# A change to a kernel

A Trainium2 kernel in raw Bass. Each change is traced through the code before it is run; then its result is given, and at the end why.

## The inputs

From the reference program:

~~~python
kernel_name = 'mk_prb_d1_jaxref_r4_4b6281'
~~~

The reference program's inputs, by name, type and shape:

~~~text
L0_attn_hidden_states: float32 [1, 2048, 512]
L0_attn_in_proj_w: float32 [2048, 512]
L0_attn_conv_w: float32 [1024, 4]
L0_attn_conv_b: float32 [1024]
L0_attn_x_proj_w: float32 [64, 1024]
L0_attn_dt_proj_w: float32 [1024, 32]
L0_attn_dt_proj_b: float32 [1024]
L0_attn_A: float32 [1024, 16]
L0_attn_D: float32 [1024]
L0_attn_out_proj_w: float32 [512, 1024]
L0_ffn_gate_w: float32 [64, 512]
L0_ffn_w_gate: float32 [64, 512, 352]
L0_ffn_w_up: float32 [64, 512, 352]
L0_ffn_w_down: float32 [64, 352, 512]
L0_ffn_sw_gate: float32 [512, 704]
L0_ffn_sw_up: float32 [512, 704]
L0_ffn_sw_down: float32 [704, 512]
~~~

## The kernel

This version passes the check below. Parts that the changes do not touch are left out, as marked.

~~~python
from contextlib import ExitStack
import concourse.bass as bass
from concourse import mybir
F32 = mybir.dt.float32
I32 = mybir.dt.int32
U32 = mybir.dt.uint32
F32R = mybir.dt.float32r
ALU = mybir.AluOpType
ACT = mybir.ActivationFunctionType
AX = mybir.AxisListType.X
P = 128
T, H = 2048, 512
KH = H // P
CH = 512
NCH = T // CH
TJ = CH // P
DI, NS, RANK, TAPS = 1024, 16, 32, 4
ND = DI // P
STEPS = NCH * ND
E, TOPK, CAP, I = 64, 6, 64, 352
NP = E // 2
ISH = 704
NI = (ISH + P - 1) // P
ITAIL = ISH - (NI - 1) * P
IK = [(0, 128), (128, 128), (256, 96)]
XS = H + E
ROWS = T + CAP
GS = 2
NG = NS // GS
EPS = 1e-5
HD = P // 2
NB = 4
DB = P // NB
NM = NS // NB
JD = 4
BTC = JD * NS
GATHER_AT, SCATTER_AT = 0, 4
DT_AT, GATE_AT, HH_AT = 1, 3, 5
WEIGHT_AT, SOFTPLUS_AT, SILU_AT, DT_COPY_AT, DIAG_AT = 2, 3, 4, 5, 6
X_LO_AT, X_HI_AT = 4, 5
NBUF = 4
assert NP == STEPS
def stage1(nc, io, keep):
    with ExitStack() as ctx:
        def sb(name, shape, dt=F32):
            return ctx.enter_context(nc.sbuf_tensor(name, shape, dt))
        def ps(name, shape):
            return ctx.enter_context(nc.psum_tensor(name, shape, F32))
        def sem(name):
            return ctx.enter_context(nc.semaphore(name))
# ... lines 51 to 54 left out
        xp = [sb(f"xT_parts_{n}", [P, 2, KH, CH], F32R) for n in ("hi", "lo")]
        dtr0, dtx = keep["dtr0"], keep["dtx"]
        xnT = dtr0
# ... lines 58 to 76 left out
        with ExitStack() as own:
            eioi = own.enter_context(nc.sbuf_tensor("expert_iota_i", [P, TJ, E], I32))
# ... lines 79 to 88 left out
        V = sb("rank_candidates", [E, CAP + CH])
# ... lines 90 to 99 left out
        pT = ps("p_xT", [P, KH, CH])
# ... lines 101 to 106 left out
        pL_scatter = pIn[1][:, 0:NP]
        s_x, s_w = sem("x_loaded"), sem("weights_loaded")
        s_const, s_ident = sem("constants_set"), sem("identity_set")
        s_var, s_rstd, s_xn = sem("var_ready"), sem("rstd_ready"), sem("xn_ready")
        s_xT, s_xnT = sem("xT_in_psum"), sem("xnT_ready")
        s_lps, s_lT, s_lg = sem("logitsT_in_psum"), sem("logitsT_ready"), sem("logits_in_psum")
        s_sh, s_ex, s_sc = sem("shift_ready"), sem("exp_ready"), sem("scores_ready")
        s_val, s_vps, s_V, s_list = sem("rank_ready"), sem("rankT_in_psum"), sem("rankT_ready"), sem("chunk_searched")
        s_in, s_acc, s_conv, s_xt = sem("in_proj_in_psum"), sem("conv_first_tap"), sem("conv_done"), sem("conv_out_ready")
        s_sps, s_ssm = sem("ssm_in_psum"), sem("ssm_ready")
        s_xns, s_xts, s_bcs = sem("xn_stored"), sem("xt_stored"), sem("bc_stored")
        s_whi, s_wlo, s_xhi, s_xlo = (sem(f"{n}_in_ready") for n in ("w_hi", "w_lo", "x_hi", "x_lo"))
        s_win = [sem(f"w_in_loaded{n}") for n in range(3)]
        s_zps, s_sz, s_szs = sem("gate_in_psum"), sem("silu_gate_ready"), [sem(f"silu_gate_stored{b}") for b in range(2)]
        s_z, s_zd = sem("zeros_set"), sem("zeros_stored")
        s_dve, s_halo = sem("vector_chain"), sem("halo_moved")
        s_dt0ps, s_z0, s_dt0, s_spread = sem("first_dt_in_psum"), sem("first_softplus_parts"), sem("first_dt_ready"), sem("first_dt_spread")
        s_lid, s_lps2, s_idx = sem("lists_ready"), sem("lists_in_psum"), sem("lists_stored")
        s_xTs, s_btps, s_bt = sem("xnT_stored"), sem("BT_in_psum"), sem("BT_ready")
        order = [("x", 0), ("x", 1)]
        for d in range(2, ND):
            order += [("x", d)] + ([("gate", d - 2)] if d - 2 < ND // 2 else [])
        order += [("gate", d) for d in range(ND // 2, ND)]
        w_cut = (0, ND // 2, ND + ND // 2, 2 * ND)
        RSTD_AT, RANKS_TURN, X_TURN, SEARCHES, PER_CHUNK = 12, 12, 12, CAP // 16, (T // P) // (NCH - 1)
        bank = {tile: n % 2 for n, tile in enumerate(order)}
        XT_CUT = 5
        xt_v = io["xt_d"][0:STEPS].rearrange("(c d) p t -> c p d t", d=ND)
        xn_v = io["xn_d"][0:T, :].rearrange("(c j p) h -> c p j h", p=P, j=TJ)
        block = ctx.enter_context(nc.Block())
        @block.sync
        def _(sp):
            def load_x(c):
                if c > 0:
                    sp.wait_ge(s_x, 16 * c)
                sp.dma_start(x[:, TJ * c:TJ * c + TJ, :], io["x"][c * CH:(c + 1) * CH, :].rearrange("(j p) h -> p j h", p=P)).then_inc(s_x, 16)
            load_x(0)
            sp.dma_start(wgate[:, :, :], io["w_router"]).then_inc(s_w, 16)
            sp.dma_start(wxp[:, :, :], io["w_x_proj"]).then_inc(s_w, 16)
            sp.dma_start(cw[:, :, :], io["conv_w"]).then_inc(s_w, 16)
            sp.dma_start(cb[:, :], io["conv_b"]).then_inc(s_w, 16)
            for n in range(3):
                sp.dma_start(win[:, w_cut[n]:w_cut[n + 1], :], io["w_in"][:, w_cut[n]:w_cut[n + 1], :]).then_inc(s_win[n], 16)
            for c in range(1, NCH):
                load_x(c)
            sp.wait_ge(s_z, 1)
            sp.dma_start(io["xn_d"][T:ROWS, :], zero[0:CAP, :]).then_inc(s_zd, 16)
            def clear_sums(n):
                rows = slice(n * P, (n + 1) * P)
                for a in range(2):
                    sp.dma_start(io["moe"][a * ROWS:(a + 1) * ROWS, :][rows, :], zero[:, 0:H]).then_inc(s_zd, 16)
            def store_gates(c, tiles):
                for d in tiles:
                    sp.wait_ge(s_sz, ND * c + d + 1)
                    sp.dma_start(io["sz_d"][ND * c + d], sz[:, d % 2, :]).then_inc(s_szs[d % 2], 16)
            for c in range(NCH):
                sp.wait_ge(s_xnT, c + 1)
                sp.dma_start(io["xnT_d"][c], xnT[:, :, :]).then_inc(s_xTs, 16)
                store_gates(c, range(1))
                sp.wait_ge(s_sc, c + 1)
                sp.dma_start(xn_v[c], xs[:, :, :]).then_inc(s_xns, 16)
                store_gates(c, range(1, ND // 2))
                if c == NCH - 1:
# ... lines 170 to 173 left out
                    sp.wait_ge(s_lps, NCH)
                    sp.wait_ge(s_xlo, NCH)
                    for b in range(NB):
                        for p in range(NB):
                            sp.dma_start(dtr0[DB * p:DB * p + DB, b, :], zl0[DB * b:DB * b + DB, :]).then_inc(s_spread, 16)
                for h in range(2):
# ... lines 180 to 185 left out
                    own = slice(0, XT_CUT) if h == 0 else slice(XT_CUT, ND)
                    sp.wait_ge(s_xt, ND * c + own.stop)
                    sp.dma_start(xt_v[c][:, own, :], xt[:, own, :]).then_inc(s_xts, 16)
                sp.wait_ge(s_ssm, c + 1)
                for h in range(2):
                    own = slice(c * CH + h * CH // 2, c * CH + (h + 1) * CH // 2)
                    sp.dma_start(io["ts_d"][c][:, h * CH // 2:(h + 1) * CH // 2], ssm[E * h:E * h + RANK, :]).then_inc(s_bcs, 16)
                    sp.dma_start(io["bc_d"][:, own], ssm[E * h + RANK:E * h + E, :]).then_inc(s_bcs, 16)
                if c == NCH - 1:
                    sp.wait_ge(s_val, NCH)
# ... lines 196 to 219 left out
        def _(pool):
            pool.memset(zero[:, :], 0.0).then_inc(s_z, 1)
            pool.memset(ident[:, :], 0.0).then_inc(s_ident, 1)
            pool.memset(mhalf[:, :], -0.5).then_inc(s_const, 1)
            pool.wait_ge(s_ident, 1)
            pool.affine_select(out=ident[:, :], in_=ident[:, :], compare_op=ALU.not_equal, fill=1.0, base=0,
                               pattern=[[-1, P]], channel_multiplier=1).then_inc(s_ident, 1)
            pool.iota(eioi[:, :, :], [[0, TJ], [1, E]], base=0, channel_multiplier=0).then_inc(s_const, 1)
            pool.iota(tioi[:, :], [[-P, NCH * TJ]], base=T, channel_multiplier=-1).then_inc(s_const, 1)
            pool.iota(sioi[:, :], [[1, CAP]], base=0, channel_multiplier=0).then_inc(s_const, 1)
            pool.memset(BT[:, NCH * BTC:], 0.0).then_inc(keep["s_sel"], 1)
            pool.wait_ge(s_const, 1)
            pool.wait_ge(s_ident, 2)
            def rstds(c):
                pool.wait_ge(s_var, c + 1)
                pool.tensor_tensor(rstd[:, :], vare[:, :], mhalf[:, :], ALU.pow).then_inc(s_rstd, 1)
            def w_lo(c, n):
                half, d = order[n]
                tile = d if half == "x" else ND + d
                pool.wait_ge(s_whi, 2 * ND * c + (n + 1))
                pool.tensor_tensor(wp[1][:, n % 2, :], win[:, tile, :], wp[0][:, n % 2, :], ALU.subtract).then_inc(s_wlo, 1)
            def x_lo(c):
                pool.wait_ge(s_xhi, c + 1)
                pool.tensor_tensor(xp[1][:, c % 2, :, :], xnT[:, :, :], xp[0][:, c % 2, :, :], ALU.subtract).then_inc(s_xlo, 1)
            def first_diagonals(k):
                pool.wait_ge(s_bt, 1)
                pool.wait_ge(s_xn, 2 * TJ)
                pool.tensor_tensor(diag[:, k, :].rearrange("p (a r) -> p a r", a=ND), sel[:, :].unsqueeze(1).to_broadcast([P, ND, HD]),
                                   BT[:, k * ND:k * ND + ND].unsqueeze(2).to_broadcast([P, ND, HD]), ALU.mult).then_inc(keep["s_diag"], 1)
            def first_dt():
                pool.wait_ge(s_z0, 4)
                pool.tensor_tensor(zl0, r0, zl0, ALU.add).then_inc(s_dt0, 1)
                pool.wait_ge(tile_in.s_xa, 32)
                pool.wait_ge(s_dt0, 1)
                by_row = "p (i j r) -> p i j r"
                pool.tensor_tensor(dtx[:, :].rearrange("p (j i r) -> p i j r", i=2, j=JD), zl0.rearrange(by_row, i=2, j=JD),
                                   tile_in.xa[:, 0, :].rearrange(by_row, i=2, j=JD), ALU.mult).then_inc(s_dt0, 1)
            rstds(0)
            pool.tensor_tensor(sel[:, :], ident[:, 0:P // 2], ident[:, P // 2:P], ALU.add).then_inc(keep["s_sel"], 1)
            pool.wait_ge(keep["s_sel"], 2)
            pool.tensor_tensor(sel4[:, :], sel[:, 0:DB], sel[:, DB:HD], ALU.add).then_inc(keep["s_sel"], 1)
            for c in range(NCH):
                for n in range(2 * ND):
                    w_lo(c, n)
                    if c < NCH - 1 and n == RSTD_AT:
                        rstds(c + 1)
                    if c == NCH - 1 and n == 1:
                        first_dt()
                    if c == NCH - 1 and 2 <= n < 2 + ND:
                        first_diagonals(n - 2)
                if c < NCH - 1:
                    x_lo(c + 1)
            pool.wait_ge(s_zd, 16 * (1 + 2 * T // P))
            for a in range(2):
                pool.dma_start(io["moe"][a * ROWS + T:(a + 1) * ROWS, :], io["moe"][a * ROWS:a * ROWS + CAP, :]).then_inc(keep["s_sc"], 16)
                pool.wait_ge(keep["s_sc"], 16 * a + 16)
        @block.vector
        def _(dve):
            dve.memset(xr[:, :, CH:CH + TAPS - 1], 0.0).then_inc(s_conv, ND)
            dve.memset(V[:, :], 0.0).then_inc(s_dve, 1)
            dve.wait_ge(s_const, 4)
            dve.tensor_copy(eio[:, :, :], eioi[:, :, :]).then_inc(s_dve, 1)
            dve.tensor_copy(tio[:, :], tioi[:, :]).then_inc(s_dve, 1)
            dve.tensor_copy(sio[:, :], sioi[:, :]).then_inc(s_dve, 1)
            done = [4]
            def chain(ins):
                done[0] += 1
                return ins.then_inc(s_dve, 1)
            def settled():
                dve.wait_ge(s_dve, done[0])
            def ln_stats(c):
                dve.wait_ge(s_x, 16 * c + 16)
                for j in range(TJ):
                    chain(dve.bn_stats(stats[:, j, :], x[:, c * TJ + j, :]))
                settled()
                for j in range(TJ):
                    chain(dve.bn_aggr(mv[:, j, :], stats[:, j, :]))
                settled()
                dve.tensor_scalar(vare[:, :], mv[:, :, 1], EPS, None, ALU.add).then_inc(s_var, 1)
            def ln_norm(c):
                dve.wait_ge(s_rstd, c + 1)
                if c > 0:
                    dve.wait_ge(s_xns, 16 * c)
                for j in range(TJ):
                    dve.tensor_scalar(xs[:, j, 0:H], x[:, c * TJ + j, :],
                                      mv[:, j, 0:1], rstd[:, j:j + 1], ALU.subtract, ALU.mult).then_inc(s_xn, 1)
            def conv(c, d):
                for k in range(TAPS - 1):
                    if k == 0:
                        dve.wait_ge(s_acc, ND * c + d + 1)
                    else:
                        settled()
                    ins = dve.scalar_tensor_tensor(xt[:, d, :], xr[:, d, k:k + CH], cw[:, d, k:k + 1],
                                                   xt[:, d, :], ALU.mult, ALU.add)
                    ins.then_inc(s_conv, 1) if k == TAPS - 2 else chain(ins)
            def softmax_shift(c):
                dve.wait_ge(s_lg, 2 * c + 2)
                chain(dve.tensor_reduce(mx[:, :], lg, AX, ALU.max))
                settled()
                dve.tensor_tensor(sh[:, :, :], lg, mx[:, :].unsqueeze(2).to_broadcast([P, TJ, E]), ALU.subtract).then_inc(s_sh, 1)
            def scores(c):
                dve.wait_ge(s_ex, c + 1)
# ... lines 322 to 334 left out
            def ranks(c):
                settled()
                for k in range(TOPK):
                    chain(dve.tensor_tensor(eq[:, k, :].rearrange("p (j e) -> p j e", j=TJ), eio[:, :, :],
                                            ixf[:, :, k:k + 1].to_broadcast([P, TJ, E]), ALU.is_equal))
                settled()
                chain(dve.tensor_reduce(chosen[:, :, :].rearrange("p j e -> p (j e)"),
                                        eq[:, :, :].rearrange("p k n -> p n k"), AX, ALU.add))
                settled()
                dve.tensor_tensor(val[:, :, :], chosen[:, :, :],
                                  tio[:, c * TJ:c * TJ + TJ].unsqueeze(2).to_broadcast([P, TJ, E]), ALU.mult).then_inc(s_val, 1)
            def search(c, part):
                if part == 0:
                    dve.wait_ge(s_V, c + 1)
                for r in (2 * part, 2 * part + 1):
                    settled()
                    chain(dve.max(lst[:, 8 * r:8 * r + 8], V[:, :]))
                    settled()
                    if r < CAP // 8 - 1:
                        chain(dve.match_replace(V[:, :], lst[:, 8 * r:8 * r + 8], V[:, :], -1.0))
                if part == SEARCHES - 1 and c < NCH - 1:
                    settled()
                    dve.tensor_copy(V[:, 0:CAP], lst[:, :]).then_inc(s_list, 1)
            settled()
            ln_stats(0)
            ln_norm(0)
            dve.wait_ge(s_xhi, 1)
            dve.tensor_tensor(xp[1][:, 0, :, :], xnT[:, :, :], xp[0][:, 0, :, :], ALU.subtract).then_inc(s_xlo, 1)
            for c in range(NCH):
                last = c == NCH - 1
                if c > 0:
                    for part in range(SEARCHES):
                        search(c - 1, part)
                conv(c, 0)
                softmax_shift(c)
                conv(c, 1)
                conv(c, 2)
                scores(c)
                if last:
                    ranks(c)
# ... lines 375 to 409 left out
        def _(act):
            act.wait_ge(s_w, 64)
            def w_hi(c, n):
                c, n = (c, n) if n < 2 * ND else (c + 1, n - 2 * ND)
                if c == NCH:
                    return
                half, d = order[n]
                tile = d if half == "x" else ND + d
                if c == 0:
                    act.wait_ge(s_win[sum(tile >= w_cut[m] for m in (1, 2))], 16)
                act.activation(wp[0][:, n % 2, :], win[:, tile, :], ACT.Copy).then_inc(s_whi, 1)
            def take_xT(c):
                act.wait_ge(s_xT, c + 1)
                if c > 0:
                    act.wait_ge(s_xTs, 16 * c)
                act.activation(xnT[:, :, :], pT[:, :, :], ACT.Copy).then_inc(s_xnT, 1)
                act.activation(xp[0][:, c % 2, :, :], pT[:, :, :], ACT.Copy).then_inc(s_xhi, 1)
            def first_tap(c, d):
                act.wait_ge(s_in, ND * c + (d + 1))
                w_hi(c, order.index(("x", d)) + 2)
                act.activation(xr[:, d, TAPS - 1:], pIn[bank["x", d]][:, :], ACT.Copy)
                act.activation(xt[:, d, :], pIn[bank["x", d]][:, :], ACT.Identity, bias=cb[:, d:d + 1],
                               scale=cw[:, d, TAPS - 1:TAPS]).then_inc(s_acc, 1)
            def silu(c, d):
                act.wait_ge(s_conv, ND * c + (ND + d + 1))
                act.activation(xt[:, d, :], xt[:, d, :], ACT.Silu).then_inc(s_xt, 1)
            def silu_gate(c, d):
                act.wait_ge(s_zps, ND * c + (d + 1))
                w_hi(c, order.index(("gate", d)) + 2)
                if ND * c + d >= 2:
                    act.wait_ge(s_szs[d % 2], 8 * ND * c + 16 * (d // 2))
                act.activation(sz[:, d % 2, :], pIn[bank["gate", d]][:, :], ACT.Silu).then_inc(s_sz, 1)
            def take_V(c):
                act.wait_ge(s_vps, c + 1)
                if c > 0:
                    act.wait_ge(s_list, c)
                act.activation(V[:, CAP:], pV, ACT.Copy).then_inc(s_V, 1)
            def take_BT(c):
                act.wait_ge(s_btps, c + 1)
                act.activation(BT[:, c * BTC:c * BTC + BTC].rearrange("p (j n) -> p j n", j=JD),
                               pT[:, 0, 0:JD * E].rearrange("p (j e) -> p j e", j=JD)[:, :, RANK:RANK + NS], ACT.Copy).then_inc(s_bt, 1)
            def first_softplus():
                act.wait_ge(s_dt0ps, 1)
                act.wait_ge(keep["s_par"], 48)
                b = keep["dt_b"][:, 0:1]
                act.activation(zl0, pT[:, 1, :], ACT.Abs, bias=b).then_inc(s_z0, 1)
                act.activation(r0, pT[:, 1, :], ACT.Relu, bias=b).then_inc(s_z0, 1)
                act.wait_ge(s_z0, 2)
                act.activation(zl0, zl0, ACT.Exp, scale=-1.0).then_inc(s_z0, 1)
                act.wait_ge(s_z0, 3)
                act.activation(zl0, zl0, ACT.Ln, bias=1.0).then_inc(s_z0, 1)
            w_hi(0, 0)
            w_hi(0, 1)
            take_xT(0)
            for c in range(NCH):
                act.wait_ge(s_conv, ND * c + ND)
                act.activation(xr[:, :, 0:TAPS - 1], xr[:, :, CH:CH + TAPS - 1], ACT.Copy).then_inc(s_halo, 1)
                act.wait_ge(s_halo, c + 1)
                if c > 0:
                    act.wait_ge(s_xts, 32 * c)
                first_tap(c, 0)
                act.wait_ge(s_lps, c + 1)
                act.activation(lT[:, :], pL[:, 0:CH // 2], ACT.Copy).then_inc(s_lT, 1)
                first_tap(c, 1)
                if c > 0:
                    take_BT(c - 1)
# ... lines 476 to 506 left out
                if c > 0:
                    act.wait_ge(s_bcs, 64 * c)
                act.activation(ssm[:, :], pL[:, 0:CH // 2], ACT.Copy).then_inc(s_ssm, 1)
                if c == NCH - 2:
                    first_softplus()
            take_BT(NCH - 1)
        @block.tensor
        def _(pe):
            pe.wait_ge(s_ident, 2)
            def turn_x(c):
                if c > 0:
                    pe.wait_ge(s_xhi, c)
                if c > 1:
                    pe.wait_ge(s_bt, c - 1)
                for j in range(TJ):
                    pe.wait_ge(s_xn, TJ * c + (j + 1))
                    for k in range(KH):
                        ins = pe.transpose(pT[:, k, j * P:(j + 1) * P], xs[:, j, k * P:(k + 1) * P], ident[:, :])
                ins.then_inc(s_xT, 1)
            def token_halves(c, w, src, kinds, s_each, s_done):
                for k in range(kinds):
                    if s_each is not None:
                        pe.wait_ge(s_each, kinds * c + (k + 1))
                    for h in range(2):
                        ins = pe.matmul(pL[E * h:E * h + E, 0:CH // 2], w[:, k, :], src[:, k, h * CH // 2:(h + 1) * CH // 2],
                                        start=k == 0, stop=k == kinds - 1, skip_group_check=True)
                ins.then_inc(s_done, 1)
            def in_proj(c, n):
                half, d = order[n]
                if 2 * ND * c + n >= 2:
                    was, e = order[n - 2]
                    pe.wait_ge(s_sz if was == "gate" else s_acc, ND * (c if n >= 2 else c - 1) + (e + 1))
                pe.wait_ge(s_wlo, 2 * ND * c + (n + 1))
                parts = [(p, q, k) for p, q in ((1, 0), (0, 1), (0, 0)) for k in range(KH)]
                for at, (p, q, k) in enumerate(parts):
                    ins = pe.matmul(pIn[n % 2][:, :], wp[p][:, n % 2, k * P:(k + 1) * P], xp[q][:, c % 2, k, :],
                                    start=at == 0, stop=at == len(parts) - 1)
                ins.then_inc(s_in if half == "x" else s_zps, 1)
            def turn_BC(c):
                pe.wait_ge(s_ssm, c + 1)
                if c < NCH - 1:
                    pe.wait_ge(s_xhi, c + 2)
                for j in range(JD):
                    for h in range(2):
                        r = slice(E * h, E * h + E)
                        ins = pe.matmul(pT[r, 0, j * E:j * E + E], ssm[r, j * HD:j * HD + HD], ident[r, r],
                                        start=True, stop=True)
                ins.then_inc(s_btps, 1)
            def turn_logits(c):
                pe.wait_ge(s_lT, c + 1)
                if c > 0:
                    pe.wait_ge(s_V, c)
                for j in range(TJ):
                    r = slice(E * (j // 2), E * (j // 2) + E)
                    ins = pe.transpose(lg[:, j, :], lT[r, (j % 2) * P:(j % 2 + 1) * P], ident[r, r])
                    if j % 2 == 1:
                        ins.then_inc(s_lg, 1)
                        pe.wait_ge(s_lg, 2 * c + j // 2 + 1)
            def turn_ranks(c):
                pe.wait_ge(s_val, c + 1)
                for j in range(TJ):
                    ins = pe.transpose(pV[:, j * P:(j + 1) * P], val[:, j, :], ident[:, :])
                ins.then_inc(s_vps, 1)
            turn_x(0)
            pe.wait_ge(s_w, 64)
            for c in range(NCH):
                pe.wait_ge(s_xlo, c + 1)
                in_proj(c, 0)
                pe.wait_ge(s_xnT, c + 1)
                if c > 0:
                    pe.wait_ge(s_ssm, c)
                token_halves(c, wgate, xnT, KH, None, s_lps)
                in_proj(c, 1)
                if c > 0:
                    turn_BC(c - 1)
                turn_logits(c)
                for n in range(2, 2 * ND):
                    if n == X_TURN and c < NCH - 1:
                        turn_x(c + 1)
# ... lines 586 to 591 left out
                if c == NCH - 2:
                    pe.wait_ge(tile_in.s_wdt, 32)
                    pe.wait_ge(s_xhi, NCH)
                    pe.matmul(pT[:, 1, :], tile_in.wdt[:, :], tile_in.ts[:, :], start=True, stop=True).then_inc(s_dt0ps, 1)
            turn_BC(NCH - 1)
            pe.wait_ge(s_sz, ND * NCH)
# ... lines 598 to 600 left out
def stages2and3(nc, io, keep):
    with ExitStack() as ctx:
        def sb(name, shape, dt=F32):
            return ctx.enter_context(nc.sbuf_tensor(name, shape, dt))
        def ps(name, shape):
            return ctx.enter_context(nc.psum_tensor(name, shape, F32))
        def sem(name):
            return ctx.enter_context(nc.semaphore(name))
# ... lines 609 to 621 left out
        with ExitStack() as own:
            dtr1 = own.enter_context(nc.sbuf_tensor("dt_blocks_odd", [P, NB, CH], F32))
            dA = own.enter_context(nc.sbuf_tensor("dA", [P, NBUF, GS, CH], F32))
# ... lines 625 to 650 left out
        s_xTps, s_xT, s_gps, s_ups, s_sg, s_hh, s_hTps, s_hT, s_yps, s_yo = (
            sem("tokensT_in_psum"), sem("tokensT_ready"),
            sem("expert_g_in_psum"), sem("expert_u_in_psum"), sem("sigmoid_g_ready"), sem("h_ready"), sem("hT_in_psum"), sem("hT_ready"),
            sem("expert_y_in_psum"), sem("expert_y_ready"))
        s_past = sem("wait_passed2")
        s_sz, s_xD, s_g, s_c0 = sem("silu_gate_loaded"), sem("x_times_D_ready"), sem("gated_ready"), sem("buffers_cleared")
        CLEARED = 7
        shared = [w[:, :, :, :].rearrange("p a k i -> p (a k i)").rearrange("p (k i) -> p k i", i=ISH) for w in (wg, wu)]
        xT = xc = keep["C"]
        xp = [keep["x_parts"][:, KH * n:KH * n + KH, :] for n in range(2)]
# ... lines 661 to 669 left out
        NK = ND + NI
        def at_rows(m):
            return slice(P - ITAIL, P) if m == NI - 1 else slice(0, P)
        tiles = [(gc[:, d, :], wo[:, d, :]) for d in range(ND)] + [(hs[at_rows(m), m, :], swd[at_rows(m), m, :]) for m in range(NI)]
        def w_parts(part, m, a):
            if m == NI - 1:
                return wparts[m % 2][:, 2 * part, :, ITAIL * a:ITAIL * a + ITAIL]
            return wparts[m % 2][:, 2 * part + a, :, :]
        def k_parts(part, k, a):
            return kparts[at_rows(k - ND), 4 * part + 2 * (k % 2) + a, :]
# ... lines 680 to 682 left out
        s_xhi, s_xlo = sem("x_hi_ready"), sem("x_lo_ready")
# ... lines 684 to 693 left out
        def _(sp):
            sp.sem_inc(s_gst, 32)
            sp.sem_inc(s_sz, 16)
            def load_wd(i):
                for m, (at, k) in enumerate(IK):
                    sp.dma_start(wd[0:k, :, m, :], io["w_down"][i][:, at:at + k, :].rearrange("a p h -> p a h")).then_inc(s_wd, 16)
            def spread_dt(n):
                sp.wait_ge(s_dtc, n + 1)
                for b in range(NB):
                    for p in range(NB):
                        sp.dma_start(dtr[n % 2][DB * p:DB * p + DB, b, :], dts[DB * b:DB * b + DB, :]).then_inc(s_dtr[b], 16)
# ... lines 705 to 760 left out
            def residual_inputs(c):
                sp.wait_ge(s_base, c + 1)
                sp.wait_ge(s_res, TJ * c + 1)
                sp.wait_ge(s_xlo, KH * c + KH)
                sp.dma_start(xc[:, TJ * c:TJ * c + TJ, :], x_v[c]).then_inc(s_xc, 16)
                sp.dma_start(ma, ma_v[c]).then_inc(s_xc, 16)
                sp.dma_start(mb, mb_v[c]).then_inc(s_xc, 16)
            def store_out(c):
                for j in range(TJ):
                    sp.wait_ge(s_res, TJ * c + (j + 2))
                    sp.dma_start(out_v[c][j], res[:, j % 2, :]).then_inc(s_st[j % 2], 16)
# ... lines 772 to 781 left out
        def _(pool):
            def gather_rows(n, u):
                pool.tensor_copy(gi[:, u:u + 1], gidx[:, n:n + 1] if isinstance(n, int) else gidx[:, bass.ds(n, 1)]).then_inc(s_gi, 1)
            def gather(n, u):
                pool.wait_ge(s_gi, n + 1)
                pool.sem_inc(s_past, 1)
                pool.indirect_dma_start(xg[:, :], None, io["xn_d"],
                                        bass.IndirectOffsetOnAxis(ap=gi[:, u:u + 1].bitcast(U32), axis=0)).then_inc(s_xg, 16)
            def scatter_rows(n, u):
                pool.wait_ge(s_sc, 16 * n + 16)
                pool.tensor_copy(si[:, u:u + 1], sidx[:, n - 1:n] if isinstance(n, int) else sidx[:, bass.ds(n - 1, 1)]).then_inc(s_si, 1)
            def scatter(n, u):
                pool.wait_ge(s_yo, n + 1)
                pool.wait_ge(s_sc, 16 * n + 32)
                pool.wait_ge(s_si, n + 1)
                pool.sem_inc(s_past, 1)
                pool.indirect_dma_start(io["moe"], bass.IndirectOffsetOnAxis(ap=si[:, u:u + 1].bitcast(U32), axis=0),
                                        yo[:, u, :], None, compute_op=ALU.add).then_inc(s_sc, 16)
            gather_rows(0, 0)
            gather(0, 0)
            for t in (hh[:, :], wsc[:, :], sz):
                pool.memset(t, 0.0).then_inc(s_c0, 1)
            pool.iota(si[:, :], [[0, 2]], base=T, channel_multiplier=1).then_inc(s_si, 1)
            with pool.Fori(0, NCH // 2) as cc:
                for cp in range(2):
                    c = 2 * cc + cp
                    with pool.Fori(0, ND // 2) as j:
                        for u in range(2):
                            i = ND * c + (2 * j + u)
                            pool.wait_ge(s_C, 32 * ND * c + 32 * ND)
                            for g in range(NG):
                                m, b, q = g // NB, g % NB, g % NBUF
                                if g == GATHER_AT:
                                    gather_rows(i + 1, 1 - u)
                                if g == SCATTER_AT:
                                    scatter_rows(i + 1, 1 - u)
                                pool.wait_ge(s_sum, 2 * i + (m + 1))
                                pool.wait_ge(s_scan, NG * i + (g + 5))
                                pool.tensor_tensor(hc[m][:, b, :, :], hb[:, q, :, :],
                                                   Cb[:, NM * cp + GS * m:NM * cp + GS * m + GS, :], ALU.mult).then_inc(s_hc, 1)
                                if g == GATHER_AT:
                                    pool.wait_ge(s_xT, i + 1)
                                    gather(i + 1, 1 - u)
                                if g == SCATTER_AT:
                                    scatter(i, u)
            scatter(STEPS, 0)
            scatter_rows(STEPS + 1, 1)
            scatter(STEPS + 1, 1)
            pool.sem_inc(s_base, 1)
            with pool.Fori(0, NCH) as c:
                pool.wait_ge(s_xc, 48 * c + 48)
                pool.wait_ge(s_gu, NI * c + 1)
                for j in range(TJ):
                    pool.tensor_tensor(ma[:, j, :], ma[:, j, :], mb[:, j, :], ALU.add).then_inc(s_p1, 1)
                for j in range(TJ):
                    pool.wait_ge(s_p1, TJ * c + (j + 1))
                    own = xc[:, bass.ds(TJ * c + j, 1), :].rearrange("p a h -> p (a h)")
                    ins = pool.tensor_tensor(own, own, ma[:, j, :], ALU.add)
                ins.then_inc(s_base, 1)
        @block.vector
        def _(dve):
# ... lines 843 to 846 left out
            def next_dt(n):
                dve.wait_ge(s_zl, n + 1)
                dve.tensor_tensor(pM[:, :], pM[:, :], zl, ALU.add).then_inc(s_dt, 1)
            def next_dtx(n, u):
                dve.wait_ge(s_xa, 16 * n + 16)
                dve.wait_ge(s_dt, n + 1)
                by_row = "p (i j r) -> p i j r"
                dve.tensor_tensor(dtx.rearrange("p (j i r) -> p i j r", i=2, j=JD), pM[:, :].rearrange(by_row, i=2, j=JD),
                                  xa[:, u, :].rearrange(by_row, i=2, j=JD), ALU.mult).then_inc(s_dtx, 1)
            def gate(n, u):
                dve.wait_ge(s_gst, 16 * n + 16)
                dve.wait_ge(s_sz, 16 * n + 16)
                dve.wait_ge(s_sum, 2 * n + 2)
                dve.tensor_tensor(gb[:, u, :], pY[:, :], sz, ALU.mult).then_inc(s_g, 1)
# ... lines 861 to 865 left out
            for c in range(NCH):
                with dve.Fori(0, ND // 2) as j:
                    for u in range(2):
                        i = ND * c + (2 * j + u)
                        for g in range(NG):
# ... lines 871 to 886 left out
                            if g == X_LO_AT and c == NCH - 1 and u == 1:
                                dve.wait_ge(s_xhi, j + 1)
                                dve.tensor_tensor(xp[1][:, bass.ds(j, 1), :], xT[:, bass.ds(j, 1), :], xp[0][:, bass.ds(j, 1), :],
                                                  ALU.subtract).then_inc(s_xlo, 1)
                            if g == HH_AT:
                                dve.wait_ge(s_sg, i + 1)
# ... lines 893 to 900 left out
            def w_lo(tile, m):
                for a, w in enumerate(shared):
                    dve.wait_ge(s_whi, 2 * tile + (a + 1))
                    dve.tensor_tensor(w_parts(1, m, a), w[:, :, m * P:m * P + rows[m]], w_parts(0, m, a), ALU.subtract).then_inc(s_wlo, 1)
            def k_lo(c, k):
                for a, src in enumerate(tiles[k]):
                    dve.wait_ge(s_khi, 2 * NK * c + (2 * k + a + 1))
                    dve.tensor_tensor(k_parts(1, k, a), src, k_parts(0, k, a), ALU.subtract).then_inc(s_klo, 1)
            def x_lo(c, k):
                dve.wait_ge(s_xhi, KH * c + KH)
                dve.tensor_tensor(xp[1][:, k, :], xT[:, bass.ds(KH * c + k, 1), :].rearrange("p a t -> p (a t)"), xp[0][:, k, :],
                                  ALU.subtract).then_inc(s_xlo, 1)
            w_lo(0, 0)
            w_lo(1, 1)
# ... lines 915 to 940 left out
        def _(act):
            act.preload_act_table_set("natural_log_exp_and_others")
            act.wait_ge(s_par, 48)
            def softplus_parts(n, d):
                act.wait_ge(s_dtps, n + 1)
                b = dtb[:, d:d + 1] if isinstance(d, int) else dtb[:, bass.ds(d, 1)]
                act.activation(zl, pM[:, :], ACT.Abs, bias=b).then_inc(s_za, 1)
                act.wait_ge(s_za, n + 1)
                act.sem_inc(s_past, 1)
                act.activation(pM[:, :], pM[:, :], ACT.Relu, bias=b).then_inc(s_zr, 1)
                act.activation(zl, zl, ACT.Exp, scale=-1.0).then_inc(s_ze, 1)
            def softplus_log(n):
                act.wait_ge(s_zr, n + 1)
                act.wait_ge(s_ze, n + 1)
                act.activation(zl, zl, ACT.Ln, bias=1.0).then_inc(s_zl, 1)
            def take_dt(n, used):
                act.wait_ge(s_dtx, n + 1)
                if used is not None:
                    for b in range(NB):
                        act.wait_ge(s_dtr[b], used)
                act.activation(dts, pM[:, :], ACT.Copy).then_inc(s_dtc, 1)
            def x_times_D(i, u, d):
                act.wait_ge(s_xa, 16 * i + 16)
                act.wait_ge(s_g, i + 1)
                act.activation(pY[:, :], xa[:, u, :], ACT.Copy, scale=d).then_inc(s_xD, 1)
            def take_dtxT(n, part, used):
                act.wait_ge(s_dxTps, n + 1)
                if used is not None:
                    act.wait_ge(s_bps, used)
                own = slice(part * HD, part * HD + HD)
                act.activation(dtxT.rearrange("p (j d) -> p j d", j=JD)[:, :, own],
                               pM[:, :].rearrange("p (j d) -> p j d", j=JD)[:, :, own], ACT.Copy).then_inc(s_dxT[part], 1)
            def weight_outputs(n, u):
                col = wsc[:, n:n + 1] if isinstance(n, int) else wsc[:, bass.ds(n, 1)]
                act.wait_ge(s_yps, n + 1)
                act.wait_ge(s_sc, 16 * n + 16)
                act.activation(yo[:, u, :], pG[:, :], ACT.Copy, scale=col).then_inc(s_yo, 1)
            def take_hT(n):
                act.wait_ge(s_hTps, n + 1)
                act.activation(rows2[:, 7, 0:len(IK) * P], pU[:, 0:len(IK) * P], ACT.Copy).then_inc(s_hT, 1)
            for s_first in (s_za, s_zr, s_ze, s_zl, s_dtc):
                act.sem_inc(s_first, 1)
            take_dtxT(0, 0, None)
            act.wait_ge(s_c0, CLEARED)
            def steps(c, cp, j):
                    for u in range(2):
                        i = ND * c + (2 * j + u)
                        d = 2 * j + u
                        for g in range(NG):
# ... lines 990 to 995 left out
                            act.activation(carry[:, bass.ds(row, 1), GS * at:GS * at + GS].rearrange("p a b -> p (a b)"),
                                           hb[:, q, :, CH - 1], ACT.Copy).then_inc(s_cry, 1)
                            if g < NB:
                                act.wait_ge(s_dtr[g], 16 * NB * i + 16 * NB)
# ... lines 1000 to 1005 left out
                            if g == WEIGHT_AT:
                                weight_outputs(i, u)
                                act.wait_ge(s_xTps, i + 1)
                                for a in range(2):
                                    r = slice(CAP * a, CAP * a + CAP)
                                    act.activation(wsc[r, bass.ds(i + 2, 1)], xg[r, bass.ds(i + (H + NP * a), 1)], ACT.Copy)
                                act.activation(rows2[:, 6, :], pU[:, :], ACT.Copy).then_inc(s_xT, 1)
                            if g == DT_COPY_AT:
                                take_dt(i + 1, 16 * NB * i + 16 * NB)
# ... lines 1015 to 1023 left out
                            if g == DIAG_AT and c == NCH - 1 and u == 1:
                                act.wait_ge(s_xT3, 16)
                                act.wait_ge(s_bps, NG * ND * c + 1)
                                act.activation(xp[0][:, bass.ds(j, 1), :], xT[:, bass.ds(j, 1), :], ACT.Copy).then_inc(s_xhi, 1)
                            if g == DIAG_AT and c < NCH - 1:
                                for a in range(ND):
# ... lines 1030 to 1039 left out
            def w_hi(m, a):
                act.activation(w_parts(0, m, a), shared[a][:, :, m * P:m * P + rows[m]], ACT.Copy).then_inc(s_whi, 1)
            def silu(c, m):
                act.wait_ge(s_gu, NI * c + (m + 1))
                act.wait_ge(s_hs, NI * c + (m + 1))
                act.activation(sgs[at_rows(m), m % 2, :], pGs[m % 2][0:rows[m], :], ACT.Silu).then_inc(s_sgs, 1)
                for a in range(2):
                    w_hi((m + 2) % NI, a)
                if m in (NI - 3, NI - 2):
                    k_hi(c, m - (NI - 3))
            def k_hi(c, k):
                act.wait_ge(s_kused, NK * c + (k + 1))
                if k == 0:
                    act.wait_ge(s_gc, 16 * c + 16)
                if k >= ND:
                    act.wait_ge(s_hs, NI * c + (k - ND + 3))
                for a, src in enumerate(tiles[k]):
                    act.activation(k_parts(0, k, a), src, ACT.Copy).then_inc(s_khi, 1)
            def x_hi(c):
                act.wait_ge(s_xT3, 16 * NCH)
                act.activation(xp[0], xT[:, bass.ds(KH * c, KH), :], ACT.Copy).then_inc(s_xhi, KH)
            def out_parts(c, last):
                for k in range(2, NK):
                    k_hi(c, k)
                    if k == X_HI_AT and not last:
                        x_hi(c + 1)
# ... lines 1066 to 1089 left out
        def _(pe):
# ... lines 1091 to 1095 left out
            def dt_proj(n):
                pe.wait_ge(s_wdt, 32 * n + 32)
                pe.matmul(pM[:, :], wdt[:, :], ts[:, :], start=True, stop=True).then_inc(s_dtps, 1)
            def tokens_T(n):
                pe.wait_ge(s_xg, 16 * n + 16)
                xgk = xg[:, 0:H].rearrange("s (p k) -> s k p", k=KH)
                for k in range(KH):
                    ins = pe.transpose(pU[:, k * P:(k + 1) * P], xgk[:, k, :], ident[:, :])
                ins.then_inc(s_xTps, 1)
            def dtx_T(n):
                pe.wait_ge(s_dtx, n + 1)
                pe.wait_ge(s_dtc, n + 1)
                for j in range(JD):
                    ins = pe.transpose(pM[:, j * P:(j + 1) * P], dtx[:, j * P:(j + 1) * P], ident[:, :])
                ins.then_inc(s_dxTps, 1)
            def gate_or_up(pX, w, ks, s_done):
                for k in ks:
                    for a in range(2):
                        r = slice(CAP * a, CAP * a + CAP)
                        ins = pe.matmul(pX[r, 0:I], xgT[:, k, r], w[:, a, k, :], start=k == 0, stop=k == KH - 1)
                if KH - 1 in ks:
                    ins.then_inc(s_done, 1)
            def transpose_h(n):
                pe.wait_ge(s_hh, n + 1)
                for m, (at, k) in enumerate(IK):
                    ins = pe.transpose(pU[0:k, m * P:(m + 1) * P], hh[:, at:at + k], ident[:, :])
                ins.then_inc(s_hTps, 1)
            def down(n):
                pe.wait_ge(s_hT, n + 1)
                pe.wait_ge(s_wd, 16 * len(IK) * (n + 1))
                for m, (at, k) in enumerate(IK):
                    for a in range(2):
                        r = slice(CAP * a, CAP * a + CAP)
                        ins = pe.matmul(pG[r, :], hT[0:k, m, r], wd[0:k, a, m, :], start=m == 0, stop=m == len(IK) - 1)
                ins.then_inc(s_yps, 1)
# ... lines 1131 to 1144 left out
            def sum_states(i, m, steps_ago):
                pe.wait_ge(s_hc, NG * i + (NB * m + 8 - NG * steps_ago))
                for s in range(GS):
                    for b in range(NB):
                        ins = pe.matmul(pY[DB * b:DB * b + DB, :], sel4[:, :], hc[m][:, b, s, :],
                                        start=False, stop=m == 1 and s == GS - 1, skip_group_check=True)
                ins.then_inc(s_sum, 1)
# ... lines 1152 to 1154 left out
            for c in range(NCH):
                cp = c % 2
                with pe.Fori(0, ND) as d:
# ... lines 1158 to 1165 left out
                    dBx(i, cp, 1)
                    pe.wait_ge(s_xT, i + 1)
                    pe.wait_ge(s_yo, i + 1)
                    pe.wait_ge(s_wg, 16 * i + 16)
# ... lines 1170 to 1188 left out
            def shared_tile(c, m):
                packed = m == NI - 1
                pe.wait_ge(s_hs, NI * c + (m + 1))
                for a, pX in enumerate((pGs,) if packed else (pGs, pUs)):
                    pe.wait_ge(s_wlo, 2 * NI * c + (2 * m + (2 if packed else a + 1)))
                    pe.sem_inc(s_past, 1)
                    parts = [(w, x, k) for w, x in ((1, 0), (0, 1), (0, 0)) for k in range(KH)]
                    for at, (w, x, k) in enumerate(parts):
                        ins = pe.matmul(pX[m % 2][:, :], wparts[m % 2][:, 2 * w + a, k, :], xp[x][:, k, :],
                                        start=at == 0, stop=at == len(parts) - 1)
                ins.then_inc(s_gu, 1)
            def out_tiles(c):
                pe.wait_ge(s_res, TJ * c + 1)
                for k in range(NK):
                    pe.wait_ge(s_klo, 2 * NK * c + (2 * k + 2))
                    pe.sem_inc(s_past, 1)
                    for j in range(TJ):
                        for at, (p, q) in enumerate(((1, 0), (0, 1), (0, 0))):
                            ins = pe.matmul(pO[j][:, :], k_parts(p, k, 0)[:, j * P:(j + 1) * P], k_parts(q, k, 1),
                                            start=k == 0 and at == 0, stop=k == NK - 1 and at == 2)
                        if k == NK - 1 and j < TJ - 1:
                            ins.then_inc(s_o, 1)
                    ins.then_inc(s_kused, 1)
            pe.wait_ge(s_xlo, KH)
            pe.wait_ge(s_scan, NG * STEPS + 3)
            shared_tile(0, 0)
# ... lines 1215 to 1226 left out
            with pe.Fori(1, NCH) as c:
                pe.wait_ge(s_xlo, KH * c + KH)
                pe.sem_inc(s_past, 1)
                for m in range(NI):
                    shared_tile(c, m)
                out_tiles(c)
class TileInputs:
    def __init__(self, nc, io, ctx):
        sb = lambda name, shape: ctx.enter_context(nc.sbuf_tensor(name, shape, F32))
        self.io = io
        self.wdt = sb("w_dt", [RANK, P])
        self.ts = sb("ts_tile", [RANK, CH])
        self.xa = sb("xt_for_dtx", [P, 2, CH])
        self.wg = sb("w_gate_pair", [P, 2, KH, I])
        self.wu = sb("w_up_pair", [P, 2, KH, I])
        self.s_wg = ctx.enter_context(nc.semaphore("w_gate_loaded"))
        self.s_wu = ctx.enter_context(nc.semaphore("w_up_loaded"))
        self.s_xa = ctx.enter_context(nc.semaphore("xt_for_dtx_loaded"))
        self.s_wdt = ctx.enter_context(nc.semaphore("dt_operands_loaded"))
    def load_xa(self, sp, i):
        sp.dma_start(self.xa[:, i % 2, :], self.io["xt_d"][i]).then_inc(self.s_xa, 16)
    def load_gate(self, sp, i):
        sp.dma_start(self.wg[:, :, :, :], self.io["w_gate"].rearrange("n a (p k) i -> n p a k i", k=KH)[i]).then_inc(self.s_wg, 16)
    def load_up(self, sp, i):
        sp.dma_start(self.wu[:, :, :, :], self.io["w_up"].rearrange("n a (p k) i -> n p a k i", k=KH)[i]).then_inc(self.s_wu, 16)
    def load_dt(self, sp, i):
        sp.dma_start(self.wdt[:, :], self.io["w_dt"][i % ND]).then_inc(self.s_wdt, 16)
        sp.dma_start(self.ts[:, :], self.io["ts_d"][i // ND]).then_inc(self.s_wdt, 16)
def layer_kernel(nc, io):
    with ExitStack() as ctx:
        sb = lambda name, shape, dt=F32: ctx.enter_context(nc.sbuf_tensor(name, shape, dt))
        sem = lambda name: ctx.enter_context(nc.semaphore(name))
        with ExitStack() as own:
            dtr0 = own.enter_context(nc.sbuf_tensor("dt_blocks_even", [P, NB, CH], F32))
            diag = own.enter_context(nc.sbuf_tensor("B_diagonals", [P, 2 * ND, CH], F32))
# ... lines 1262 to 1291 left out
        def load_C(sp, c, a):
            m, own = a // 2, slice(c * CH, c * CH + CH)
            for p in (2 * (a % 2), 2 * (a % 2) + 1):
                row = NS + NM * p + m
                sp.dma_start(keep["C"][p * DB:p * DB + DB, NM * (c % 2) + m, :], io["bc_d"][row:row + 1, own].to_broadcast([DB, CH])).then_inc(keep["s_C"], 16)
        def load_xT(sp, c):
            sp.dma_start(keep["C"][:, KH * c:KH * c + KH, :], io["xnT_d"][c]).then_inc(keep["s_xT3"], 16)
        keep.update(load_C=load_C, load_xT=load_xT)
        with ExitStack() as first:
            keep["ssm"] = first.enter_context(nc.sbuf_tensor("x_proj_out", [2 * E, CH // 2], F32))
# ... lines 1302 to 1308 left out
def kernel(**inputs):
# ... lines 1310 to 1339 left out
    io = {k: nc.dram_tensor(f"in_{k}", a.shape, F32, kind="ExternalInput").ap() for k, a in arrays.items()}
    for name, shape in (("xn_d", (ROWS, XS)), ("moe", (2 * ROWS, H)), ("xt_d", (STEPS, P, CH)), ("sz_d", (STEPS, P, CH)),
                        ("g_d", (STEPS + 1, P, CH)), ("bc_d", (2 * NS, T)), ("ts_d", (NCH, RANK, CH)),
                        ("xnT_d", (NCH, P, KH, CH))):
        io[name] = nc.dram_tensor(name, shape, F32, kind="Internal").ap()
    io["out"] = nc.dram_tensor("out", (T, H), F32, kind="ExternalOutput").ap()
# ... lines 1346 to 1349 left out
~~~

## The check

Each version is built for the chip and then run in the instruction-level simulator with its race detector on. The run must end, and the outputs must be finite and agree with the reference within bounds. A version can fail by a data race, a semaphore race, a deadlock, NaN or inf, wrong values, a read of memory that it has not written, or a refusal by the build. The simulator fills memory that was never written with NaN and refuses most reads of bytes that still belong to an earlier tile.

## Change 1, to the kernel above

~~~diff
--- before.py
+++ after.py
@@ -116,6 +116,7 @@
         s_sps, s_ssm = sem("ssm_in_psum"), sem("ssm_ready")
         s_xns, s_xts, s_bcs = sem("xn_stored"), sem("xt_stored"), sem("bc_stored")
         s_whi, s_wlo, s_xhi, s_xlo = (sem(f"{n}_in_ready") for n in ("w_hi", "w_lo", "x_hi", "x_lo"))
+        s_x0, s_x0hi, s_x0lo = [sem(f"x_tile{j}_loaded") for j in range(TJ)], sem("first_x_hi_half"), sem("first_x_lo_half")
         s_win = [sem(f"w_in_loaded{n}") for n in range(3)]
         s_zps, s_sz, s_szs = sem("gate_in_psum"), sem("silu_gate_ready"), [sem(f"silu_gate_stored{b}") for b in range(2)]
         s_z, s_zd = sem("zeros_set"), sem("zeros_stored")
@@ -137,16 +138,19 @@
         @block.sync
         def _(sp):
             def load_x(c):
-                if c > 0:
-                    sp.wait_ge(s_x, 16 * c)
+                if c > 1:
+                    sp.wait_ge(s_x, 16 * (c - 1))
                 sp.dma_start(x[:, TJ * c:TJ * c + TJ, :], io["x"][c * CH:(c + 1) * CH, :].rearrange("(j p) h -> p j h", p=P)).then_inc(s_x, 16)
-            load_x(0)
+            for j in range(TJ):
+                sp.dma_start(x[:, j, :], io["x"][j * P:(j + 1) * P, :]).then_inc(s_x0[j], 16)
             sp.dma_start(wgate[:, :, :], io["w_router"]).then_inc(s_w, 16)
             sp.dma_start(wxp[:, :, :], io["w_x_proj"]).then_inc(s_w, 16)
             sp.dma_start(cw[:, :, :], io["conv_w"]).then_inc(s_w, 16)
             sp.dma_start(cb[:, :], io["conv_b"]).then_inc(s_w, 16)
             for n in range(3):
                 sp.dma_start(win[:, w_cut[n]:w_cut[n + 1], :], io["w_in"][:, w_cut[n]:w_cut[n + 1], :]).then_inc(s_win[n], 16)
+            for j in range(TJ):
+                sp.wait_ge(s_x0[j], 16)
             for c in range(1, NCH):
                 load_x(c)
             sp.wait_ge(s_z, 1)
@@ -288,8 +292,11 @@
             def settled():
                 dve.wait_ge(s_dve, done[0])
             def ln_stats(c):
-                dve.wait_ge(s_x, 16 * c + 16)
+                if c > 0:
+                    dve.wait_ge(s_x, 16 * c)
                 for j in range(TJ):
+                    if c == 0:
+                        dve.wait_ge(s_x0[j], 16)
                     chain(dve.bn_stats(stats[:, j, :], x[:, c * TJ + j, :]))
                 settled()
                 for j in range(TJ):
@@ -358,8 +365,11 @@
             settled()
             ln_stats(0)
             ln_norm(0)
-            dve.wait_ge(s_xhi, 1)
-            dve.tensor_tensor(xp[1][:, 0, :, :], xnT[:, :, :], xp[0][:, 0, :, :], ALU.subtract).then_inc(s_xlo, 1)
+            for h in range(2):
+                dve.wait_ge(s_x0hi, h + 1)
+                own = slice(KH // 2 * h, KH // 2 * h + KH // 2)
+                ins = dve.tensor_tensor(xp[1][:, 0, own, :], pT[:, own, :], xp[0][:, 0, own, :], ALU.subtract)
+                ins.then_inc(s_x0lo, 1) if h == 0 else ins.then_inc(s_xlo, 1)
             for c in range(NCH):
                 last = c == NCH - 1
                 if c > 0:
@@ -460,7 +470,12 @@
                 act.activation(zl0, zl0, ACT.Ln, bias=1.0).then_inc(s_z0, 1)
             w_hi(0, 0)
             w_hi(0, 1)
-            take_xT(0)
+            act.wait_ge(s_xT, 1)
+            for h in range(2):
+                own = slice(KH // 2 * h, KH // 2 * h + KH // 2)
+                act.activation(xp[0][:, 0, own, :], pT[:, own, :], ACT.Copy).then_inc(s_x0hi, 1)
+            act.activation(xnT[:, :, :], pT[:, :, :], ACT.Copy).then_inc(s_xnT, 1)
+            act.sem_inc(s_xhi, 1)
             for c in range(NCH):
                 act.wait_ge(s_conv, ND * c + ND)
                 act.activation(xr[:, :, 0:TAPS - 1], xr[:, :, CH:CH + TAPS - 1], ACT.Copy).then_inc(s_halo, 1)
@@ -516,6 +531,7 @@
             def turn_x(c):
                 if c > 0:
                     pe.wait_ge(s_xhi, c)
+                    pe.wait_ge(s_xnT, c)
                 if c > 1:
                     pe.wait_ge(s_bt, c - 1)
                 for j in range(TJ):
@@ -537,8 +553,14 @@
                     was, e = order[n - 2]
                     pe.wait_ge(s_sz if was == "gate" else s_acc, ND * (c if n >= 2 else c - 1) + (e + 1))
                 pe.wait_ge(s_wlo, 2 * ND * c + (n + 1))
+                if c == 0 and n == 0:
+                    pe.wait_ge(s_x0hi, 2)
                 parts = [(p, q, k) for p, q in ((1, 0), (0, 1), (0, 0)) for k in range(KH)]
                 for at, (p, q, k) in enumerate(parts):
+                    if c == 0 and n == 0 and at == KH:
+                        pe.wait_ge(s_x0lo, 1)
+                    if c == 0 and n == 0 and at == KH + KH // 2:
+                        pe.wait_ge(s_xlo, 1)
                     ins = pe.matmul(pIn[n % 2][:, :], wp[p][:, n % 2, k * P:(k + 1) * P], xp[q][:, c % 2, k, :],
                                     start=at == 0, stop=at == len(parts) - 1)
                 ins.then_inc(s_in if half == "x" else s_zps, 1)
@@ -570,7 +592,8 @@
             turn_x(0)
             pe.wait_ge(s_w, 64)
             for c in range(NCH):
-                pe.wait_ge(s_xlo, c + 1)
+                if c > 0:
+                    pe.wait_ge(s_xlo, c + 1)
                 in_proj(c, 0)
                 pe.wait_ge(s_xnT, c + 1)
                 if c > 0:
~~~

### Trace

1. The diff, hunk by hunk.
 - New semaphores: `s_x0[0..3]`, `s_x0hi`, `s_x0lo`.
 - SP `load_x`: its wait becomes `16 * (c - 1)` for c > 1. Chunk 0 becomes four DMAs into `x[:, j, :]`, and SP waits on each `s_x0[j]` before `load_x(1)`.
 - `ln_stats`: waits `s_x0[j]` per tile for c = 0, and `s_x` at `16 * c` afterwards.
 - DVE first low part: two halves, with input `pT[:, own, :]` (PSUM) in place of `xnT` (SBUF).
 - ACT: `take_xT(0)` is replaced by two half copies into `xp[0]`, then a whole `pT` copy to `xnT`, then `act.sem_inc(s_xhi, 1)`.
 - PE `turn_x`: gains a wait `s_xnT >= c`.
 - PE `in_proj(0,0)`: gains waits on `s_x0hi`, `s_x0lo` and `s_xlo` inside the group. The loop's `s_xlo` wait is kept only for c > 0.

2. Semaphores. The printed stage 1 list holds 53 and six are added, giving 59 before those of `keep` and `tile_in`. The Trainium skill gives 256 per core. This closes.

3. Loads. `s_x` now counts chunks 1, 2 and 3. `load_x(1)` has no `s_x` wait but follows four `s_x0` waits. `load_x(2)` waits 16, met only by chunk 1 in full. `load_x(3)` waits 32. One DMA is in flight on `s_x` at a time, so partial increments cannot mix. Each `s_x0[j]` has a single DMA. `ln_stats(1)` waits 16, `ln_stats(2)` 32 and `ln_stats(3)` 48, which are chunks 1, 2 and 3. The tiles 0 to 3 of `x` are each written whole by `io["x"][j * P:(j + 1) * P, :]` before `bn_stats` on tile j. `ln_norm(0)` runs on DVE after all four waits.

4. Is the early `act.sem_inc(s_xhi, 1)` dangerous? It is not attached to an activation, so it may fire before the `xnT` copy ends. Its consumers are these.
 - `turn_x(1)` waits `s_xhi >= 1`, but also `s_xnT >= 1`, which is attached to the last ACT read of `pT`. ACT is a strict FIFO, so the two half copies are over too.
 - Pool `x_lo(1)` waits 2, which needs the attached increment of `take_xT(1)`.
 - `turn_BC(0)` also waits 2.

 Can the value 1 be met by another increment? `take_xT(1)` needs `s_xT >= 2`, which follows `turn_x(1)` itself. No ambiguity remains.

5. PE `in_proj(0,0)`, with parts at 0..3 = (1,0), 4..7 = (0,1), 8..11 = (0,0). At 0 it needs `wp[1]` and all of `xp[0][:, 0]`; `s_wlo >= 1` and `s_x0hi >= 2` cover these. At 4 and 5 it reads `xp[1]` k = 0, 1, covered by `s_x0lo >= 1`. At 6 it reads k = 2, covered by `s_xlo >= 1`, which DVE raises on the second half. `start` is still only at 0, so the accumulation is unchanged. `in_proj(0,1)` follows on PE. For c = 1, `s_xlo >= 2` comes from pool `x_lo(1)`, as before.

6. Deadlock? SP issues the four tiles, the weights and `win` without waiting. DVE then normalises, PE turns, and ACT passes `s_xT >= 1` and raises `s_x0hi` twice. DVE passes 1 and 2 and raises `s_x0lo` and `s_xlo`. PE proceeds. No cycle appears.

7. Operands. Each new DVE subtract has one PSUM input (`pT`) and one SBUF input (`xp[0]`), writing SBUF. The skill allows at most one PSUM tensor input, so this is legal. `xnT` was a plain fp32 copy of `pT`, so the values are identical.

8. Who may overwrite `pT` under DVE's read? `turn_x(1)` runs at n = 12 of c = 0, after PE passed `s_xlo >= 1` in `in_proj(0,0)`. DVE's second half has completed, and its first before it. This write-after-read closes.

9. What else touches `pT` while DVE reads it? `pT` is [128, 4, 512] fp32, so each k fills one 2 KiB bank. The ACT sequence is half 0 on banks 0, 1; half 1 on banks 2, 3; then `act.activation(xnT[:, :, :], pT[:, :, :], ACT.Copy)` on banks 0 to 3. DVE half 0 starts after the first `s_x0hi`, on banks 0, 1, while ACT is on banks 2, 3, so that pair is separated. DVE half 1 starts after the second increment, so ACT half 1 has finished.

10. Is ACT's third read ordered with either DVE read? ACT has no wait between `s_x0hi` and the `xnT` copy: nothing on `s_x0lo` or `s_xlo`. DVE's only waits are `s_x0hi` 1 and 2, both earlier than that copy. So the two engines read banks 0 to 3 over all four quadrants with nothing ordering them.

11. Do the times overlap? Call the end of ACT half 0 zero. ACT half 1 lasts about 1.0 us for 1024 elements. DVE half 0 takes about 1.1 to 1.2 us at 0.96 GHz, with a PSUM operand and fp32 at 1x. The `xnT` copy of 2048 elements then runs from about 1.0 to 2.8 us, and DVE half 1 from about 1.3 to 2.5 us. The instruction intervals overlap over the same banks. Exact same-cycle collisions depend on fine timing, but nothing prevents them.

12. Does read against read matter? The bytes themselves cannot change. The Trainium skill's PSUM page, however, says a ScalarE read with a VectorE read of one bank and quadrant at once raises `PSUM_COLLISION`, and that colliding readers mostly get wrong data. In the old code DVE read `xnT` in SBUF, after ACT's `s_xhi`, so `pT` had only ACT as reader. Elsewhere the kernel orders such pairs: `take_dt` waits `s_dtx` although its copy of `pM` needs only the sum, so ACT's read follows DVE's read in `next_dtx`. The new pair has no such wait.

13. Forecast. Loads, counts, `s_xhi`, the PE group and the overwrite of `pT` all close. The one open place is ACT's whole read of `pT` for `xnT`, unordered with both DVE reads of the same banks. It is present on every schedule as a missing order. A PSUM bank conflict is the expected failure. The remaining doubt is whether the race detector counts two reads; if it does not, the version passes.

Verdict before the run: it fails with a data race (chance of passing: 42 in 100).

### Result

The version failed with a data race.

~~~text
PsumBankConflict: PSUM bank conflict (core 0): DVE READ(p_xT) and the earlier Activation READ(p_xT) both use PSUM bank 0, partitions 0-31, and nothing orders them: the earlier instruction is Activation instruction #5 and engine DVE is only synchronized with Activation instructions through #3.
Prior Instruction I-1049 : ACT Activation out=[dt.float32@dt_blocks_even_set:[[2048, 128], [1, 2048]]] in=[dt.float32@p_xT_set:[[2048, 128], [1, 2048]], 0, 1, 0] func=ActivationFunctionType.Copy  update:S[xnT_ready]++1
Current Instruction I-507 : DVE TensorTensor wait:S[first_x_hi_half]>=1 out=[dt.float32r@xT_parts_lo_set:[[4096, 128], [1, 1024]]] in=[dt.float32@p_xT_set:[[2048, 128], [1, 1024]], dt.float32r@xT_parts_hi_set:[[4096, 128], [1, 1024]]] op=AluOpType.subtract  update:S[first_x_lo_half]++1
~~~

## Trying a fix

Step 10 found it: I-1049, Activation #5, is the `xnT` copy; I-507 is DVE's first half, whose `s_x0hi` wait reaches only #3, ACT's first half. The copy must follow both DVE reads; `s_xlo >= 1`, raised by the second subtract, orders both.

~~~diff
--- before.py
+++ after.py
@@ -475,4 +475,5 @@
                 own = slice(KH // 2 * h, KH // 2 * h + KH // 2)
                 act.activation(xp[0][:, 0, own, :], pT[:, own, :], ACT.Copy).then_inc(s_x0hi, 1)
+            act.wait_ge(s_xlo, 1)
             act.activation(xnT[:, :, :], pT[:, :, :], ACT.Copy).then_inc(s_xnT, 1)
             act.sem_inc(s_xhi, 1)
~~~

Both DVE reads now end before ACT reads all four banks; the halves that remain concurrent use different banks. DVE needs only `s_x0hi`, raised before the new wait, so no cycle forms. Pool's next `s_xlo` increment needs `s_xhi >= 2`, which ACT raises after this wait, so the count is unambiguous. The `sem_inc` on `s_xhi` stays guarded by `s_xnT`. A fault hidden behind the first message is the main remaining risk. Chance of passing: 88 in 100.

The patched version passed the check.

The run confirms that `act.wait_ge(s_xlo, 1)` quiets the message and brings no deadlock or wrong values; the patched version was not run on a chip. It cures the fault: every ACT read for `xnT` follows both DVE reads. The copy did not have to come second, as the try says it must: the rule asks only that the reads be ordered, so a wait of DVE on `s_xnT` before both subtracts would order them too. It gives up any overlap of that copy with the subtracts, though its part on banks 0 and 1 needs only `s_x0lo`. The early half copies and subtracts of the change stay.

## Why change 1 failed

The deciding rule is that ScalarE and VectorE must not access one PSUM bank and quadrant at the same time, reads included; the Trainium skill's PSUM page states it. In the passing kernel DVE read the SBUF copy `xnT` after `s_xhi`, so it never read `pT` here.

A chip can be harmed too, where the reads overlap in time: the skill reports `PSUM_COLLISION` and mostly wrong data.

The trace in hindsight. The forecast was right about the failure expected, though its chance of passing was 42 in 100. Steps 10 and 12 decided it.

Step 4 is false where "Its consumers are these" lists three: `pe.wait_ge(s_xhi, NCH)` before the first dt matmul is a fourth. It needs 4, met only with the attached increment of `take_xT(3)`, so the early increment does no harm there. The calls of `take_xT` for the later chunks stand in left-out lines; this count, and that of `s_xlo` in the try, take them to follow in chunk order.

Step 1 is false in one detail: `pe.wait_ge(s_x0hi, 2)` stands before the first matmul of the group, not inside it. Step 5 uses it rightly.

The result settles the doubt in step 13: the race detector does count two reads. The timing in step 11 remains an estimate, not run on a chip. The patched version leaves the early `act.sem_inc(s_xhi, 1)` in place and passes.

To carry over. When a change moves a VectorE operand from an SBUF copy to the PSUM tile it was copied from, list every ScalarE read of those banks as well as the writes. Check that each pair on one bank and quadrant is ordered, by a wait or a chain of waits, since reads by two engines of one bank and quadrant at the same time conflict.
